# A change to a kernel

A Trainium2 kernel in Tile. Each change is traced through the code before it is run; then its result is given, and at the end why.

## The inputs

The reference program's inputs, by name, type and shape:

~~~text
L0_attn_x: float32 [8, 512, 512]
L0_attn_W_in: float32 [2048, 512]
L0_attn_conv_w: float32 [1024, 1, 4]
L0_attn_conv_b: float32 [1024]
L0_attn_W_x: float32 [33, 1024]
L0_attn_A_log: float32 [1024, 16]
L0_attn_dt_bias: float32 [1024]
L0_attn_out_W: float32 [512, 1024]
L0_attn_D: float32 [1024]
L0_ffn_ln1_w: float32 [512]
L0_ffn_ln2_w: float32 [512]
L0_ffn_Wq: float32 [512, 512]
L0_ffn_Wk: float32 [512, 512]
L0_ffn_Wv: float32 [512, 512]
L0_ffn_Wo: float32 [512, 512]
L0_ffn_A: float32 [512, 16]
L0_ffn_B: float32 [16, 2048]
L0_ffn_W_in_base: float32 [2048, 512]
L0_ffn_W_up_base: float32 [2048, 512]
L0_ffn_W_down: float32 [512, 2048]
~~~

## The kernel

This version passes the check below. Parts that the changes do not touch are left out, as marked.

~~~python
import math
from contextlib import ExitStack
import concourse.bass as bass
import concourse.tile as tile
from concourse import mybir
from concourse._compat import with_exitstack
from concourse.bass import ts
from concourse.masks import make_identity
F32 = mybir.dt.float32
AF = mybir.ActivationFunctionType
ALU = mybir.AluOpType
AX = mybir.AxisListType
PSUM = bass.MemoryType.PSUM
DRAM = bass.MemoryType.DRAM
P = 128
NB = 8
S = 512
DM = 512
KT = DM // P
TT = S // P
DI = 1024
ND = DI // P
NS = 16
NH = 16
HD = DM // NH
HG = NH * HD // P
NF = 2048 // P
R = 16
LN_EPS = 1e-5
RMS_EPS = 1e-6
MOD_SCALE = 0.1
MASKED = -1e30
QD = 32
@with_exitstack
def mamba_gated_ffn_kernel(
# ... lines 36 to 52 left out
    lora_a: bass.AP,
    lora_b: bass.AP,
    w_ffn: bass.AP,
    out: bass.AP,
):
    nc = tc.nc
    const = ctx.enter_context(tc.tile_pool(name="const", bufs=1))
    dram = ctx.enter_context(tc.tile_pool(name="scratch", bufs=1, space=DRAM))
    scr_x = [dram.tile([P, 2 * KT, S], F32, tag=f"scr_x{b}", name=f"scr_x{b}") for b in range(NB)]
    scr_m = [dram.tile([R, S], F32, tag=f"scr_m{b}", name=f"scr_m{b}") for b in range(NB)]
    scr_c = [dram.tile([DI, S], F32, tag=f"scr_c{b}", name=f"scr_c{b}") for b in range(NB)]
    scr_r = [dram.tile([S], F32, tag=f"scr_r{b}", name=f"scr_r{b}") for b in range(NB)]
    scr_a = dram.tile([NS, DI], F32, tag="scr_a", name="scr_a")
    ident = const.tile([P, P], F32, tag="ident", name="ident")
    make_identity(nc, ident)
    stats = const.tile([P, NB, TT, 2], F32, tag="stats", name="stats")
    wp = ctx.enter_context(tc.tile_pool(name="w", bufs=1))
    act = ctx.enter_context(tc.tile_pool(name="act", bufs=2))
    xcp = ctx.enter_context(tc.tile_pool(name="xcp", bufs=2 * ND))
    tmc = ctx.enter_context(tc.tile_pool(name="tmc", bufs=2))
    ps_1 = ctx.enter_context(tc.tile_pool(name="ps_1", bufs=2, space=PSUM))
    ctx.enter_context(tc.manual_schedule())
    banks = {"n": 0, "second": None, "special": None}
    def bank(name):
        if banks["special"]:
            return banks["special"](name)
        banks["n"] += 1
        pool = banks["second"] if banks["second"] and banks["n"] % 2 else ps_1
        return pool.tile([P, 512], F32, tag="mm", name=name)
    xnt, ht = {}, {}
    def load_xn(b):
        xnt[b] = act.tile([P, KT, S], F32, tag="xnt", name=f"xnt_{b}")
        nc.sync.dma_start(xnt[b], scr_x[b][:, :KT, :])
    def load_h(b):
        ht[b] = act.tile([P, KT, S], F32, tag="ht", name=f"ht_{b}", bufs=1)
        nc.sync.dma_start(ht[b], scr_x[b][:, KT:, :])
        modh[b] = act.tile([2 * QD, S], F32, tag="modh", name=f"modh_{b}", bufs=1)
        for i in range(2):
            nc.sync.dma_start(modh[b][i * QD : i * QD + R, :], scr_m[b])
    xc, gates, mlp, modh, spread, ys = {}, {}, {}, {}, {}, {}
    cw = wp.tile([P, ND, 4], F32, tag="cw", name="cw")
    cb = wp.tile([P, ND], F32, tag="cb", name="cb")
    dsk = wp.tile([P, ND], F32, tag="dsk", name="dsk")
    dtb = wp.tile([P, ND], F32, tag="dtb", name="dtb")
    wx = wp.tile([P, ND, 2 * NS + 1], F32, tag="wx", name="wx")
    lob = wp.tile([2 * QD, NF // 2, P], F32, tag="lob", name="lob")
    an = wp.tile([P, ND * 4, 4], F32, tag="an", name="an")
    ones = wp.tile([P, P], F32, tag="ones", name="ones")
    mb = wp.tile([P, 1], F32, tag="mb", name="mb")
    sel = wp.tile([P, 4, QD], F32, tag="sel", name="sel")
    lift = wp.tile([P, 3, P], F32, tag="lift", name="lift")
    parts_p = wp.tile([P, S], F32, tag="parts_p", name="parts_p")
    def constants():
        st = {}
        def loads():
            al = xcp.tile([P, 512], F32, tag="xc", name="al")
            st["al"] = al[:, : ND * NS].rearrange("p (d n) -> p d n", n=NS)
            nc.sync.dma_start(st["al"], a_log)
            for t, src in ((cw, conv_w), (cb, conv_b), (dsk, d_skip), (dtb, dt_bias), (wx, w_x)):
                nc.sync.dma_start(t, src)
            for i in range(2):
                nc.sync.dma_start(
                    lob[i * QD : i * QD + R],
                    lora_b.rearrange("r (f i c) -> i r f c", i=2, c=P)[i],
                )
        def decay_rates():
            for h in range(2):
                ps = bank(f"ps_al_{h}")
                for d in range(4):
                    nc.tensor.transpose(ps[:NS, ts(d, P)], st["al"][:, 4 * h + d, :], ident)
                alt = xcp.tile([P, 512], F32, tag="xc", name=f"alt_{h}")
                nc.vector.tensor_copy(alt[:NS, :], ps[:NS, :])
                nc.sync.dma_start(scr_a[:, ts(h, 512)], alt[:NS, :])
            for n in range(NS):
                nc.sync.dma_start(
                    an[n * 8 : n * 8 + 8], scr_a[n].rearrange("(g c i) -> c g i", c=8, i=4)
                )
            nc.vector.tensor_scalar(cw, cw, 0.5, None, ALU.mult)
            nc.vector.tensor_scalar(cb, cb, 0.5, None, ALU.mult)
            dts = wp.tile([P, 1], F32, tag="dts", name="dts")
            nc.vector.reduce_sum(dts, dtb, axis=AX.X)
            ps = bank("ps_dtb")
            nc.tensor.matmul(ps[:, 0:1], lhsT=ones, rhs=dts, start=True, stop=True)
            nc.vector.tensor_scalar(mb, ps[:, 0:1], 1.0 / DI, None, ALU.mult)
        def lifting():
            nc.gpsimd.memset(parts_p, 0.0)
            nc.gpsimd.memset(lift, 0.0)
            for i, (at, step) in enumerate(((0, -1), (NS, -1), (2 * NS, 0))):
                w = lift[:, i, :].rearrange("p (n c) -> p n c", n=NS)
                for half in range(2):
                    nc.gpsimd.affine_select(
                        out=w, in_=w, pattern=[[step, NS], [0, P // NS]],
                        compare_op=ALU.not_equal, fill=1.0, base=-at - 64 * half,
                        channel_multiplier=1,
                    )
        def selection():
# ... lines 149 to 151 left out
            for i in range(4):
                w = xcp.tile([P, 512], F32, tag="xc", name=f"sel_{i}")
                w = w.rearrange("p (n m) -> p n m", m=QD)
                nc.gpsimd.memset(w, 0.0)
                nc.gpsimd.affine_select(
                    out=w, in_=w, pattern=[[-QD, NS], [-1, QD]], compare_op=ALU.not_equal,
                    fill=1.0, base=i, channel_multiplier=4,
                )
                nc.vector.reduce_sum(sel[:, i, :], w.rearrange("p n m -> p m n"), axis=AX.X)
        return loads, decay_rates, selection
    def in_proj(b, c):
        w = loaded.pop(("win", b, c))
        ps = bank(f"ps_in_{b}_{c}")
        for kt in range(KT):
            nc.tensor.matmul(
                ps, lhsT=w[:, kt, :], rhs=xnt[b][:, kt, :], start=(kt == 0), stop=(kt == KT - 1)
            )
        return ps
    loaded = {}
    def load_win(b, c):
        w = wp.tile([P, KT, P], F32, tag="win", name=f"win_{b}_{c}", bufs=3)
        nc.sync.dma_start(w, w_in[c])
        loaded["win", b, c] = w
    def load_gu(b, f):
        w = wp.tile([P, 2, KT, P], F32, tag="wgu", name=f"wgu_{b}_{f}", bufs=3)
        nc.sync.dma_start(w, w_ffn[f][:, :2])
        loaded["wgu", b, f] = w
    def load_down(b, m, q):
        w = wst.tile([P, NF // 4, P], F32, tag="wd", name=f"wd_{b}_{m}_{q}", bufs=4)
        nc.sync.dma_start(w, w_ffn[ts(q, NF // 4), :, 2, m, :].rearrange("f p c -> p f c"))
        loaded["wd", b, m, q] = w
    def load_out(b, m, q):
        w = wst.tile([P, ND // 2, P], F32, tag="wout", name=f"wout_{b}_{m}_{q}", bufs=3)
        nc.sync.dma_start(w, out_w[:, ts(q, ND // 2), ts(m, P)])
        loaded["wout", b, m, q] = w
    def conv_in(b, d, when=(1, 1, 2, 4)):
        st = {}
        def taps():
            ps = st["ps"]
            acc = st["acc"]
            for k in (2, 1, 0):
                sh = 3 - k
                nc.vector.scalar_tensor_tensor(
                    acc[:, sh:], ps[:, : S - sh], cw[:, d, k : k + 1], acc[:, sh:],
                    ALU.mult, ALU.add,
                )
        def tanh():
            nc.scalar.activation(st["ps"], st["acc"], AF.Tanh)
        def silu():
            t = xcp.tile([P, S], F32, tag="xc", name=f"xc_{b}_{d}")
            nc.vector.scalar_tensor_tensor(t, st["ps"], 1.0, st["acc"], ALU.add, ALU.mult)
            xc[b, d] = t
        def store():
            nc.sync.dma_start(scr_c[b][ts(d, P), :], xc[b, d])
        def run():
            ps = in_proj(b, d)
            acc = tmc.tile([P, S], F32, tag="conv", name=f"conv_{b}_{d}")
            nc.scalar.activation(acc, ps, AF.Identity, bias=cb[:, d : d + 1], scale=cw[:, d, 3:4])
            st.update(ps=ps, acc=acc)
            return list(zip(when, (taps, tanh, silu, store)))
        return [(4, [("win", lambda: load_win(b, d))], run)]
    def z_gate(b, d):
        st = {}
        def gate():
            t = tmp.tile([P, S], F32, tag="z", name=f"z_{b}_{d}", bufs=1)
            nc.vector.scalar_tensor_tensor(t, st["th"], 1.0, st["ps"], ALU.add, ALU.mult)
            gates[b, d] = t
        def run():
            ps = in_proj(b, ND + d)
            th = tmp.tile([P, S], F32, tag="th", name=f"zth_{b}_{d}", bufs=3)
            nc.scalar.activation(th, ps, AF.Tanh, scale=0.5)
            st.update(ps=ps, th=th)
            return [(1, gate)]
        return [(4, [("win", lambda: load_win(b, ND + d))], run)]
    def gate_up(b, fp):
        st = {}
        def product(i, which):
            w = loaded["wgu", b, 2 * fp + i]
            ps = bank(f"ps_gu_{b}_{fp}_{i}_{which}")
            for kt in range(KT):
                nc.tensor.matmul(
                    ps, lhsT=w[:, which, kt, :], rhs=ht[b][:, kt, :],
                    start=(kt == 0), stop=(which == 1 and kt == KT - 1),
                )
            st[i, which] = ps
            return []
        def modulated():
            for i in range(2):
                nc.tensor.matmul(
                    st[i, 0], lhsT=lob[i * QD : i * QD + R, fp, :],
                    rhs=modh[b][i * QD : i * QD + R, :], start=False, stop=True,
                )
            for i in range(2):
                th = tmp.tile([P, S], F32, tag="th", name=f"gth_{b}_{fp}_{i}", bufs=3)
                nc.scalar.activation(th, st[i, 0], AF.Tanh, scale=0.5)
                st["th", i] = th
            return [(1, lambda: gate(0)), (1, lambda: gate(1))]
        def gate(i):
            m = mp.tile([P, S], F32, tag="m", name=f"m_{b}_{2 * fp + i}")
            nc.vector.scalar_tensor_tensor(m, st["th", i], 1.0, st[i, 0], ALU.add, ALU.mult)
            mlp[b, 2 * fp + i] = m
        def up(i):
            m = mlp[b, 2 * fp + i]
            nc.vector.scalar_tensor_tensor(m, m, 0.5, st[i, 1], ALU.mult, ALU.mult)
        def second(i):
            product(i, 1)
            loaded.pop(("wgu", b, 2 * fp + i))
            return [(2, lambda: up(i))]
        return [
            (4, [("wgu", lambda: load_gu(b, 2 * fp))], lambda: product(0, 0)),
            (4, [("wgu", lambda: load_gu(b, 2 * fp + 1))], lambda: product(1, 0)),
            (1, [], modulated),
            (4, [], lambda: second(0)),
            (4, [], lambda: second(1)),
        ]
    silus = {}
    def down_proj(b, m):
        st = {}
        def down(q):
            if q == 0:
                st["acc"] = bank(f"ps_acc_{b}_{m}")
            w = loaded.pop(("wd", b, m, q))
            for j in range(NF // 4):
                f = q * (NF // 4) + j
                nc.tensor.matmul(
                    st["acc"], lhsT=w[:, j, :], rhs=mlp[b, f], start=(f == 0), stop=(f == NF - 1)
                )
            return [(1, residual), (2, product)] if q == 3 else []
        def residual():
            f = tmp.tile([P, S], F32, tag="f", name=f"f_{b}_{m}", bufs=KT + 1)
            nc.vector.tensor_tensor(f, st["acc"], xnt[b][:, m, :], ALU.add)
            nc.scalar.activation(st["acc"], f, AF.Tanh, scale=0.5)
            st["f"] = f
        def product():
            f = st["f"]
            nc.vector.scalar_tensor_tensor(f, st["acc"], 1.0, f, ALU.add, ALU.mult)
            silus[b, m] = f
        return [
            (4, [("wd", lambda q=q: load_down(b, m, q))], lambda q=q: down(q)) for q in range(4)
        ]
    def finish(b, m):
        st = {}
        def out_proj(q):
            if q == 0:
                st["ps"] = bank(f"ps_out_{b}_{m}")
            w = loaded.pop(("wout", b, m, q))
            for d in range(4 * q, 4 * q + 4):
                nc.tensor.matmul(
                    st["ps"], lhsT=w[:, d % 4, :], rhs=xc[b, d], start=(d == 0),
                    stop=(d == ND - 1),
                )
            if q == 1:
                return [(1, product), (3, turn), (5, add), (7, store)]
            return []
        def product():
            f = st["f"] = silus.pop((b, m))
            nc.vector.scalar_tensor_tensor(f, f, 0.5, st["ps"], ALU.mult, ALU.mult)
            xt = tmp.tile([P, S], F32, tag="f", name=f"fx_{b}_{m}", bufs=KT + 1)
            xt = xt.rearrange("p (t c) -> p t c", t=TT)
            nc.sync.dma_start(xt, x[b, :, ts(m, P)].rearrange("(t p) c -> p t c", p=P))
            st["xt"] = xt
        def turn():
            ps = bank(f"ps_turn_{b}_{m}")
            for tt in range(TT):
                nc.tensor.transpose(ps[:, ts(tt, P)], st["f"][:, ts(tt, P)], ident)
            st["pt"] = ps
        def add():
            xt = st["xt"]
            nc.vector.tensor_tensor(
                xt, st["pt"].rearrange("p (t c) -> p t c", t=TT), xt, ALU.add
            )
        def store():
            nc.sync.dma_start(out[b, :, ts(m, P)].rearrange("(t p) c -> p t c", p=P), st["xt"])
        return [
            (4, [("wout", lambda: load_out(b, m, 0))], lambda: out_proj(0)),
            (5, [("wout", lambda: load_out(b, m, 1))], lambda: out_proj(1)),
        ]
    def step_size(b):
        st = {}
        W = 2 * NS + 1
        def project():
            ps = bank(f"ps_p_{b}")
            for d in range(ND):
                at = 64 * (d % 2)
                nc.tensor.matmul(
                    ps[at : at + W, :], lhsT=wx[:, d, :], rhs=xc[b, d], start=(d < 2),
                    stop=(d >= ND - 2),
                )
            def copies():
                for at in (0, 64):
                    nc.scalar.copy(parts_p[at : at + W, :], ps[at : at + W, :])
                st["parts"] = parts_p
            return [(1, copies)]
        def lifted(i, name):
            ps = bank(f"ps_{name}_{b}")
            nc.tensor.matmul(ps, lhsT=lift[:, i, :], rhs=parts_p, start=True, stop=True)
            return ps
        def turned():
            ps = bank(f"ps_v_{b}")
            for tt in range(TT):
                nc.tensor.matmul(
                    ps[:, tt : tt + 1], lhsT=st["parts"][:, ts(tt, P)], rhs=lift[:, 2, 0:1],
                    start=True, stop=True,
                )
            st["v"] = ps[:, :TT]
            return [(1, exponential), (2, logarithm), (3, softplus)]
        def exponential():
            s = tmc.tile([P, 5, TT], F32, tag="sp", name=f"sp_{b}")
            st["sp"] = v, ee, ww, ln, dd = [s[:, i, :] for i in range(5)]
            nc.vector.tensor_scalar(v, st["v"], mb, None, ALU.add)
            nc.scalar.activation(ww, v, AF.Abs)
            nc.scalar.activation(ee, ww, AF.Exp, scale=-1.0)
        def logarithm():
            v, ee, ww, ln, dd = st["sp"]
            nc.vector.tensor_scalar(ww, ee, 1.0, None, ALU.add)
            nc.scalar.activation(ln, ww, AF.Ln)
            nc.vector.tensor_scalar(dd, ww, 1.0, None, ALU.subtract)
            nc.vector.tensor_scalar(ww, dd, 0.0, None, ALU.is_equal)
            nc.vector.tensor_tensor(dd, dd, ww, ALU.add)
            nc.vector.reciprocal(dd, dd)
            nc.vector.tensor_tensor(dd, dd, ee, ALU.mult)
        def softplus():
            v, ee, ww, ln, dd = st["sp"]
            nc.vector.tensor_tensor(ln, ln, ww, ALU.add)
            nc.vector.tensor_tensor(ln, ln, dd, ALU.mult)
            nc.vector.scalar_tensor_tensor(dd, v, 0.0, ln, ALU.max, ALU.add)
            dg = tmc.tile([P, TT, P], F32, tag="conv", name=f"dg_{b}")
            nc.vector.tensor_tensor(
                dg, ident.unsqueeze(1).to_broadcast([P, TT, P]),
                dd.unsqueeze(2).to_broadcast([P, TT, P]), ALU.mult,
            )
            st["dg"] = dg
        def step():
            ps = bank(f"ps_dt_{b}")
            nc.tensor.matmul(
                ps, lhsT=ones, rhs=st["dg"].rearrange("p t c -> p (t c)"), start=True, stop=True
            )
            st["sd"] = act.tile([P, S], F32, tag="dt", name=f"dt_{b}")
            nc.scalar.copy(st["sd"], ps)
            return []
        def output():
            ps = lifted(1, "cc")
            sc = act.tile([P, S], F32, tag="cc", name=f"cc_{b}")
            nc.scalar.copy(sc, ps)
            st["sc"] = sc
            return []
        def input_():
            ps = lifted(0, "bb")
            sb = act.tile([P, S], F32, tag="bb", name=f"bb_{b}")
            def scaled():
                nc.vector.tensor_tensor(sb, ps, st["sd"], ALU.mult)
                spread[b] = (sb, st["sc"], st["sd"])
            return [(1, scaled)]
# ... lines 405 to 408 left out
    STEPS = ND * 8
    TOTAL = NB * STEPS
    xs = {}
    def place(k):
        b, r = divmod(k, STEPS)
        cbk, r = divmod(r, 8)
        ip, j = divmod(r, 4)
        return b, cbk, j, 2 * ip
    def load_scan(k):
        if k >= TOTAL:
            return
        b, cbk, j, i0 = place(k)
        t = scan.tile([P, 2, S], F32, tag="x", name=f"x_{k}")
        r = scr_c[b][cbk * P + j * QD : cbk * P + (j + 1) * QD, :]
        r = r.rearrange("(c i) t -> c (i t)", i=4)[:, i0 * S : (i0 + 2) * S]
        nc.sync.dma_start(t, r.partition_broadcast(NS))
        xs[k] = t
    def decays(k, n):
        if k >= TOTAL:
            return
        b, cbk, j, i0 = place(k)
        g = cbk * NS + j * 4 + i0 + n
        nc.scalar.activation(
            decay[n][:, 1:], spread[b][2][:, 1:], AF.Exp, scale=an[:, g // 4, g % 4 : g % 4 + 1]
        )
    def inputs(k):
# ... lines 435 to 438 left out
        if k % 2 == 0:
            if k % STEPS == 0:
                nc.scalar.copy(dtb_ps, spread[b][0])
            nc.vector.tensor_tensor(t, t, dtb_ps.unsqueeze(1).to_broadcast([P, 2, S]), ALU.mult)
        else:
            nc.gpsimd.tensor_tensor(
                t, t, spread[b][0].unsqueeze(1).to_broadcast([P, 2, S]), ALU.mult
            )
    def scan_half(k, n):
        t = xs[k][:, n, :]
        nc.vector.tensor_tensor_scan(t, decay[n], t, 0.0, ALU.mult, ALU.add)
    def outputs(k):
        b = place(k)[0]
        t = xs[k]
        nc.gpsimd.tensor_tensor(
            t, t, spread[b][1].unsqueeze(1).to_broadcast([P, 2, S]), ALU.mult
        )
    def sum_states(k):
        b, cbk, _, i0 = place(k)
        if i0 == 0:
            ys[b, cbk] = ps_y.tile([P, S], F32, tag="y", name=f"y_{b}_{cbk}")
        y = ys[b, cbk]
        for n in range(2):
            for j in range(4):
                nc.tensor.matmul(
                    y[ts(j, QD), :], lhsT=sel[:, i0 + n, :], rhs=xs[k - 3 + j][:, n, :],
                    start=(i0 + n == 0), stop=(i0 + n == 3),
                )
        for j in range(4):
            xs.pop(k - 3 + j)
        return [(1, lambda: finish_y(b, cbk))] if i0 == 2 else []
    def finish_y(b, d):
        t, y = xc[b, d], ys.pop((b, d))
        nc.vector.scalar_tensor_tensor(y, t, dsk[:, d : d + 1], y, ALU.mult, ALU.add)
        nc.vector.scalar_tensor_tensor(t, y, 0.5, gates.pop((b, d)), ALU.mult, ALU.mult)
    def batch_parts(b):
        pairs = [gate_up(b, fp) for fp in range(NF // 2)]
        convs, sizes = [], ([], [], [], [], [])
        parts = list(pairs[0])
        if 0 < b < NB - 1:
            parts.insert(1, (0, [], lambda: load_xn(b + 1)))
        if b + 1 < NB:
            convs = [conv_in(b + 1, d) for d in range(ND)]
            sizes = step_size(b + 1)
        if b > 0:
            for m in range(KT):
                parts += finish(b - 1, m)
        for i in range(1, NF // 2):
            for _ in range(2 if i == 4 else 1):
                if convs:
                    parts += convs.pop(0)
            parts += pairs[i]
        for m in range(KT):
            down = down_proj(b, m)
            if m == 1:
                parts += sizes[0] + down[:1] + sizes[1] + down[1:]
            elif m == 2:
                parts += down[:2] + sizes[2] + down[2:3] + sizes[3] + down[3:]
            elif m == 3:
                parts += sizes[4] + down
            else:
                parts += down
            if m == 0 and b + 1 < NB:
                parts.append((0, [], lambda: load_h(b + 1)))
        total = sum(p[0] for p in parts) + 4 * ND
        done, out_, z = 0, [], 0
        for p in parts:
            while z < ND and done >= total * (8 * z + 5) / STEPS:
                out_ += z_gate(b, z)
                done += 4
                z += 1
            out_.append(p)
            done += p[0]
        while z < ND:
            out_ += z_gate(b, z)
            z += 1
        return out_
    queue = []
    limits = {"win": 3, "wgu": 3, "wd": 4, "wout": 3}
    held = {}
    state = {"load": 0, "run": 0, "chunk": 0, "units": 0, "wait": False}
    later = {}
    def prefetch():
        while not state["wait"] and state["load"] < min(len(queue), state["run"] + 8):
            for kind, fn in queue[state["load"]][1]:
                if held.get(kind, 0) >= limits[kind] - 1:
                    return
                held[kind] = held.get(kind, 0) + 1
                fn()
            state["load"] += 1
    def run_part():
        prefetch()
        units, loads, fn = queue[state["run"]]
        state["run"] += 1
        for kind, _ in loads:
            held[kind] -= 1
        for delay, f in fn() or []:
            later.setdefault(state["chunk"] + delay, []).append(f)
        prefetch()
        state["units"] += units
        return units
    def next_chunk():
        state["chunk"] += 1
        for f in later.pop(state["chunk"], []):
            f()
    def flush():
        while later:
            next_chunk()
    with ExitStack() as c1:
        wa = c1.enter_context(tc.tile_pool(name="a_w", bufs=1))
        big = c1.enter_context(tc.tile_pool(name="a_big", bufs=2))
        sm = c1.enter_context(tc.tile_pool(name="a_small", bufs=6))
        pp = c1.enter_context(tc.tile_pool(name="a_p", bufs=2))
        ps_s = c1.enter_context(tc.tile_pool(name="a_ps_s", bufs=3, space=PSUM))
        ZW = NH * R + R
        xts = {}
        def load_x(b):
            xts[b] = []
            for tt in range(TT):
                xt = xcp.tile([P, DM], F32, tag="xc", name=f"xt_{b}_{tt}")
                nc.sync.dma_start(xt, x[b, ts(tt, P), :])
                xts[b].append(xt)
        load_x(0)
        ln1 = wa.tile([P, KT], F32, tag="ln1", name="ln1")
        nc.sync.dma_start(ln1, ln1_w)
        wq = wa.tile([P, HG, KT, P], F32, tag="wq", name="wq")
        nc.sync.dma_start(wq, w_q)
        wk = wa.tile([P, HG, KT, P], F32, tag="wk", name="wk")
        nc.sync.dma_start(wk, w_k)
        a_sb = wa.tile([P, KT, R], F32, tag="a_sb", name="a_sb")
        nc.sync.dma_start(a_sb, lora_a)
        wo = pp.tile([P, KT, DM], F32, tag="p3", name="wo", bufs=1)
        nc.sync.dma_start(wo, w_o)
        wv = pp.tile([P, KT, DM], F32, tag="pt0", name="wv", bufs=1)
        nc.sync.dma_start(wv, w_v)
        ln2 = wa.tile([P, KT], F32, tag="ln2", name="ln2")
        nc.sync.dma_start(ln2, ln2_w)
        nc.gpsimd.memset(ones, 1.0)
        eps_ln = wa.tile([P, 1], F32, tag="eps_ln", name="eps_ln")
        nc.vector.memset(eps_ln, LN_EPS)
        eps_rms = wa.tile([P, 1], F32, tag="eps_rms", name="eps_rms")
        nc.vector.memset(eps_rms, RMS_EPS)
        mask = wa.tile([P, P], F32, tag="mask", name="mask")
# ... lines 582 to 587 left out
        for i in range(2):
            z = wa.tile([P, TT, HG, 4, 2 * R], F32, tag=f"z{i}", name=f"z{i}")
            nc.gpsimd.memset(z, 1.0)
            zs.append(z)
        woab = wa.tile([P, HG, 4, R], F32, tag="woab", name="woab")
        nc.gpsimd.memset(woab, 0.0)
        wz = wa.tile([P, KT, ZW], F32, tag="wz", name="wz")
        scale = 1.0 / math.sqrt(HD)
        xnT, rms, norm, qks, probs, pts, outs, has, mos = {}, {}, {}, {}, {}, {}, {}, {}, {}
        def scale_weights(w, by, kt, engine):
            if engine is nc.scalar:
                engine.activation(w[:, :, kt, :], w[:, :, kt, :], AF.Copy, scale=by[:, kt : kt + 1])
            else:
                engine.tensor_scalar(
                    w[:, :, kt, :], w[:, :, kt, :], by[:, kt : kt + 1], None, ALU.mult
                )
        fold = {}
        def fold_output(hg):
            ps = bank(f"ps_woa_{hg}")
            for jt in range(KT):
                nc.tensor.matmul(
                    ps[:, :R], lhsT=wo[:, jt, ts(hg, P)], rhs=a_sb[:, jt, :],
                    start=(jt == 0), stop=(jt == KT - 1),
                )
            for h in range(4):
                nc.vector.tensor_copy(woab[ts(h, HD), hg, h, :], ps[ts(h, HD), :R])
        def turn_values(hg):
            if hg == 0:
                fold["wvt"] = act.tile([P, HG, DM], F32, tag="ht", name="wvt", bufs=1)
            ps = bank(f"ps_wvt_{hg}")
            for kt in range(KT):
                nc.tensor.transpose(ps[:, ts(kt, P)], wv[:, kt, ts(hg, P)], ident)
            nc.scalar.copy(fold["wvt"][:, hg, :], ps)
        def fold_values(i):
            if i == 0:
                t = pp.tile([P, 4, 3 * P], F32, tag="pt1", name="wzt", bufs=1)
# ... lines 624 to 648 left out
        def statistics(b, mv=None, sd=None):
            st = {"mv": mv, "sd": sd}
            def moments(tt):
                if tt == 0:
                    st["mv"] = sm.tile([P, TT, 2], F32, tag="mv", name=f"mv_{b}")
                bn = sm.tile([P, nc.vector.BN_STATS_DIM], F32, tag="bn", name=f"bn_{b}_{tt}")
                nc.vector.bn_stats(out=bn, in_=xts[b][tt])
                nc.vector.bn_aggr(out=st["mv"][:, tt, :], in_=bn)
            def deviation():
                st["sd"] = sm.tile([P, TT], F32, tag="sd", name=f"sd_{b}")
                nc.scalar.activation(st["sd"], st["mv"][:, :, 1], AF.Sqrt, bias=eps_ln)
            def variance():
                mv = st["mv"]
                rstd = stats[:, b, :, 1]
                nc.vector.reciprocal(rstd, st["sd"])
                v2 = sm.tile([P, TT], F32, tag="v2", name=f"v2_{b}")
                nc.vector.tensor_tensor(v2, mv[:, :, 1], rstd, ALU.mult)
                nc.vector.tensor_tensor(v2, v2, rstd, ALU.mult)
                st["v2"] = v2
                nc.vector.tensor_copy(stats[:, b, :, 0], mv[:, :, 0])
                norm[b] = []
            def root():
                st["sd2"] = sm.tile([P, TT], F32, tag="sd2", name=f"sd2_{b}")
                nc.scalar.activation(st["sd2"], st["v2"], AF.Sqrt, bias=eps_rms)
            def ends():
                rs2 = sm.tile([P, TT], F32, tag="rs2", name=f"rs2_{b}")
                nc.vector.reciprocal(rs2, st["sd2"])
                rows = pp.tile([P, S], F32, tag="rms", name=f"rms_{b}")
                rms[b] = (rs2, rows)
                if b == 0:
                    dg = pp.tile([P, S], F32, tag="o_sb", name="dg")
# ... lines 680 to 692 left out
        def first_input():
            st = {}
            mv = sm.tile([P, TT, 2], F32, tag="mv", name="mv_0")
            sd = sm.tile([P, TT], F32, tag="sd", name="sd_0")
            norm[0] = []
            def moments(tt):
                bn = sm.tile([P, nc.vector.BN_STATS_DIM], F32, tag="bn", name=f"bn_0_{tt}")
                nc.vector.bn_stats(out=bn, in_=xts[0][tt])
                nc.vector.bn_aggr(out=mv[:, tt, :], in_=bn)
                nc.scalar.activation(
                    sd[:, tt : tt + 1], mv[:, tt, 1:2], AF.Sqrt, bias=eps_ln
                )
            def turned(tt, deviated):
                if not deviated:
                    nc.vector.reciprocal(stats[:, 0, tt, 1:2], sd[:, tt : tt + 1])
                    nc.vector.tensor_copy(stats[:, 0, tt, 0:1], mv[:, tt, 0:1])
                normalise(0, tt)
                ps = bank(f"ps_x_0_{tt}")
                for kt in range(KT):
                    nc.tensor.transpose(ps[:, ts(kt, P)], norm[0][tt][:, ts(kt, P)], ident)
                nc.scalar.copy(
                    xnT[0][:, :, ts(tt, P)], ps.rearrange("p (k c) -> p k c", k=KT)
                )
            ln1s = wa.tile([P, KT], F32, tag="ln1s", name="ln1s")
# ... lines 717 to 737 left out
        def normalise(b, tt):
            if tt == 0:
                xnT[b] = act.tile([P, KT, S], F32, tag="xnt", name=f"xnT_{b}")
            n = xcp.tile([P, DM], F32, tag="xc", name=f"xn_{b}_{tt}")
            nc.vector.tensor_scalar(
                n, xts[b][tt], stats[:, b, tt, 0:1], stats[:, b, tt, 1:2],
                ALU.subtract, ALU.mult,
            )
            norm[b].append(n)
        def turn(b, kt):
            ps = bank(f"ps_x_{b}_{kt}")
            for tt in range(TT):
                nc.tensor.transpose(ps[:, ts(tt, P)], norm[b][tt][:, ts(kt, P)], ident)
            if kt % 2 == 0:
                nc.vector.tensor_copy(xnT[b][:, kt, :], ps)
            else:
                nc.scalar.copy(xnT[b][:, kt, :], ps)
            if kt == KT - 1:
                nc.sync.dma_start(scr_x[b][:, :KT, :], xnT[b])
        def weigh(b):
            hT = act.tile([P, KT, S], F32, tag="ht", name=f"hT_{b}", bufs=1)
            for kt in range(KT):
                nc.gpsimd.tensor_tensor(hT[:, kt, :], xnT[b][:, kt, :], rms[b][1], ALU.mult)
                nc.gpsimd.tensor_scalar(
                    hT[:, kt, :], hT[:, kt, :], ln2[:, kt : kt + 1], None, ALU.mult
                )
            nc.gpsimd.dma_start(scr_x[b][:, KT:, :], hT)
        def values(b, tt):
# ... lines 766 to 777 left out
            if tt == 0:
                has[b] = sm.tile([P, TT, R], F32, tag="ha", name=f"ha_{b}", bufs=2)
            nc.vector.tensor_scalar(has[b][:, tt, :], ps[:, NH * R : ZW], rs2, None, ALU.mult)
        def query_key(b, hg, nm):
            ps = bank(f"ps_{nm}_{b}_{hg}")
            w = wq if nm == "q" else wk
            for kt in range(KT):
                nc.tensor.matmul(
                    ps, lhsT=w[:, hg, kt, :], rhs=xnT[b][:, kt, :],
                    start=(kt == 0), stop=(kt == KT - 1),
                )
            t = pp.tile([P, S], F32, tag=nm, name=f"{nm}_{b}_{hg}")
            nc.vector.tensor_tensor(t, ps, rms[b][1], ALU.mult)
            qks[b, hg, nm] = t
        def scores(b, hg, qt):
# ... lines 793 to 795 left out
            sc = [ps_s.tile([P, 2, 512], F32, tag="s", name=f"s_{at}_{i}") for i in range(2)]
# ... lines 797 to 801 left out
            mx = [sm.tile([P, 2], F32, tag="mx", name=f"mx_{at}_{i}") for i in range(2)]
# ... lines 803 to 808 left out
            pr = pp.tile([P, 4, w], F32, tag=f"p{qt}", name=f"p_{b}_{hg}_{qt}", bufs=1)
            probs[b, hg, qt] = pr
            def exps(i):
                for n in range(2):
                    nc.scalar.activation(
                        pr[:, 2 * i + n, :], sc[i][:, n, :w], AF.Exp, bias=mx[i][:, n : n + 1]
                    )
            return exps
        def turn_probs(b, hg, kt, qt, engine):
            if qt == kt:
                pts[b, hg, kt] = pp.tile(
# ... lines 820 to 832 left out
        def attend(b, hg):
            ps = bank(f"o_ps_{b}_{hg}")
            for kt in range(TT):
                pt = pts.pop((b, hg, kt))
                for h in range(4):
                    nc.tensor.matmul(
                        ps[ts(h, HD), kt * P :], lhsT=zs[b % 2][:, kt, hg, h, :],
                        rhs=pt[:, h, :], start=(kt == 0), stop=(kt == TT - 1),
                    )
            o_sb = pp.tile([P, S], F32, tag="o_sb", name=f"o_{b}_{hg}")
            nc.scalar.copy(o_sb, ps)
            outs[b, hg] = o_sb
        def divide(b, hg):
# ... lines 846 to 850 left out
            den = sm.tile([P, TT, 4], F32, tag="den", name=f"den_{b}_{hg}")
            nc.vector.reciprocal(den, v[:, :, :, R])
            if hg == 0:
                mos[b] = pp.tile([P, TT, R, NH], F32, tag="mo", name=f"mo_{b}", bufs=1)
# ... lines 855 to 859 left out
        def modulation(b):
            at = sm.tile([P, TT, R], F32, tag="at", name=f"at_{b}", bufs=2)
# ... lines 862 to 864 left out
            def turned():
                ps = bank(f"ps_mod_{b}")
                for tt in range(TT):
                    nc.tensor.transpose(ps[:R, ts(tt, P)], at[:, tt, :], ident)
                mt = tmc.tile([P, S], F32, tag="conv", name=f"mod_t_{b}")[:R, :]
                nc.vector.tensor_copy(mt, ps[:R, :])
                nc.gpsimd.dma_start(scr_m[b], mt)
            return turned
        ORDER = (
# ... lines 874 to 878 left out
        ORDER = tuple(o.split() for o in ORDER)
        FOLLOW = ((3, 4), (4, 4), (2, 2), (3, 4))
        later_a = {}
        clock = [0]
        def piece(fn, *args):
            clock[0] += 1
            for f in later_a.pop(clock[0], []):
                f()
            return fn(*args) if fn else None
        def after(delay, f):
            later_a.setdefault(clock[0] + delay, []).append(f)
# ... lines 890 to 902 left out
        sizes = step_size(0)
        def in_special(get, part):
            def run():
                banks["special"] = get
                r = part[2]()
                banks["special"] = None
                return r
            for delay, f in piece(run) or []:
                after(delay, f)
        def convolution(d):
            pair = ps_s.tile([P, 2, 512], F32, tag="s", name=f"s_conv_{d}")
            when = (2, 7, 9, 11) if d % 2 else (3, 7, 9, 11)
            in_special(lambda name: pair[:, 0, :], conv_in(0, d, when)[0])
            if d + 3 < ND:
                load_win(0, d + 3)
            elif d == ND - 3:
                load_h(0)
            elif d == ND - 1:
                load_xn(1)
                queue.extend(batch_parts(0))
                prefetch()
        def steps_of_time(i):
            pair = ps_s.tile([P, 2, 512], F32, tag="s", name=f"s_steps_{i}")
            in_special(lambda name: pair[:, 0, :], sizes[i][0])
        items = [(b, hg) for b in range(NB) for hg in range(HG)]
        for g in range(len(items)):
# ... lines 929 to 961 left out
            for s in range(TT):
                for w in ORDER[s]:
# ... lines 964 to 986 left out
                    elif todo[w]:
                        f = todo[w].pop(0)
                        if w in ("x", "z"):
                            piece(f)
# ... lines 991 to 995 left out
                if (b, hg, s) in const_steps:
                    const_steps[b, hg, s]()
            assert not any(todo.values())
        last = items[-1]
        spare = {}
        def in_spare(fn, *args):
            i = spare["n"] = spare.get("n", -1) + 1
            pair = ps_s.tile([P, 2, 512], F32, tag="s", name=f"s_spare_{i}")
            def run():
                banks["special"] = lambda name: pair[:, 0, :]
                r = fn(*args)
                banks["special"] = None
                return r
            return piece(run)
        def turns_of_last(*which):
            for w in which:
                piece(turn_probs, *last, int(w[0]), int(w[1]), w[2])
        piece(attend, *items[-2])
        turns_of_last("00a", "01d", "11a")
# ... lines 1015 to 1023 left out
        turns_of_last("23a", "33d")
        state["wait"] = True
        piece(run_part)
        in_spare(attend, *last)
        steps_of_time(4)
        in_spare(divide, *last)
        mod = modulation(NB - 1)
        piece(run_part)
        in_spare(mod)
        while later_a:
            piece(None)
    wst = ctx.enter_context(tc.tile_pool(name="wst", bufs=2))
    mp = ctx.enter_context(tc.tile_pool(name="mp", bufs=NF))
    scan = ctx.enter_context(tc.tile_pool(name="scan", bufs=10))
    tmp = ctx.enter_context(tc.tile_pool(name="tmp", bufs=2))
    banks["second"] = ctx.enter_context(tc.tile_pool(name="ps_2", bufs=2, space=PSUM))
    ps_y = ctx.enter_context(tc.tile_pool(name="ps_y", bufs=1, space=PSUM))
    ps_a = ctx.enter_context(tc.tile_pool(name="ps_a", bufs=1, space=PSUM))
    decay = [ps_a.tile([P, S], F32, tag=f"decay{n}", name=f"decay_{n}") for n in range(2)]
    for n in range(2):
        nc.vector.memset(decay[n][:, 0:1], 0.0)
    dtb_ps = ps_a.tile([P, S], F32, tag="dtb_ps", name="dtb_ps")
    for k in range(4):
        load_scan(k)
    state["wait"] = False
    run_part()
    flush()
# ... lines 1051 to 1053 left out
    bursts = {}
    for b in range(NB):
        n0 = len(queue) if b else 0
        if b:
            queue.extend(batch_parts(b))
        total = sum(p[0] for p in queue[n0:])
        ahead = 0 if b else state["units"]
        done = 0
        total -= ahead
        for s in range(STEPS):
            k = b * STEPS + s
            for c in range(2):
                next_chunk()
                if c == 1 and k in bursts:
                    for delay, f in sum_states(bursts.pop(k)):
                        later.setdefault(state["chunk"] + delay, []).append(f)
                while state["run"] < len(queue) and done < total * (2 * s + c + 1) / (2 * STEPS):
                    done += run_part()
                decays(k + c, 1 - c)
                scan_half(k, c)
# ... lines 1074 to 1078 left out
            inputs(k + 2)
    while bursts:
        k = min(bursts)
        for _ in range(2):
            if state["run"] < len(queue):
                run_part()
            next_chunk()
        for delay, f in sum_states(bursts.pop(k)):
            later.setdefault(state["chunk"] + delay, []).append(f)
        next_chunk()
    for m in range(KT):
        queue.extend(finish(NB - 1, m))
    while state["run"] < len(queue):
        run_part()
        next_chunk()
    flush()
def _laid_out(inputs):
    import numpy as np
    a = {k: np.asarray(v) for k, v in inputs.items()}
    def chunks(w):
        return w.reshape(-1, P, w.shape[1] // P, P).transpose(0, 3, 2, 1)
    def inner(w):
        w = w.reshape(w.shape[0] // P, P, *w.shape[1:])
        return w.transpose(1, 0, *range(2, w.ndim))
    down = a["L0_ffn_W_down"].T.reshape(NF, P, 1, KT, P)
    gate = chunks(a["L0_ffn_W_in_base"])[:, :, None]
    up = chunks(a["L0_ffn_W_up_base"])[:, :, None]
    laid = {
# ... lines 1107 to 1121 left out
        "lora_a": inner(a["L0_ffn_A"]),
        "lora_b": a["L0_ffn_B"],
        "w_ffn": np.concatenate([gate, up, down], axis=2),
    }
    return {k: np.ascontiguousarray(v) for k, v in laid.items()}
def kernel(**inputs):
    import concourse.bacc as bacc
    from concourse.bass_utils import run_bass_kernel_spmd
    nc = bacc.Bacc("TRN2", target_bir_lowering=False, num_devices=1)
    arrays, args = {}, []
    for name, a in _laid_out(inputs).items():
        arrays[f"in_{name}"] = a
        args.append(
            nc.dram_tensor(f"in_{name}", a.shape, mybir.dt.from_np(a.dtype), kind="ExternalInput").ap()
        )
    out = nc.dram_tensor("out_0", (NB, S, DM), F32, kind="ExternalOutput").ap()
# ... lines 1138 to 1142 left out
~~~

## The check

Each version is built for the chip and then run in the instruction-level simulator with its race detector on. The run must end, and the outputs must be finite and agree with the reference within bounds. A version can fail by a data race, a semaphore race, a deadlock, NaN or inf, wrong values, a read of memory that it has not written, or a refusal by the build. The simulator fills memory that was never written with NaN and refuses most reads of bytes that still belong to an earlier tile. Tile gives a tile its slot at its first write; tiles of one tag take their slots in the order in which the code first writes them, while other ready work may be reordered; a deadlock over slots is found when the kernel is built.

## Change 1, to the kernel above

~~~diff
--- before.py
+++ after.py
@@ -86,8 +86,8 @@
     def load_h(b):
         ht[b] = act.tile([P, KT, S], F32, tag="ht", name=f"ht_{b}", bufs=1)
         nc.sync.dma_start(ht[b], scr_x[b][:, KT:, :])
-        modh[b] = act.tile([2 * QD, S], F32, tag="modh", name=f"modh_{b}", bufs=1)
-        for i in range(2):
+        modh[b] = act.tile([4 * QD, S], F32, tag="modh", name=f"modh_{b}", bufs=1)
+        for i in range(4):
             nc.sync.dma_start(modh[b][i * QD : i * QD + R, :], scr_m[b])
     xc, gates, mlp, modh, spread, ys = {}, {}, {}, {}, {}, {}
     cw = wp.tile([P, ND, 4], F32, tag="cw", name="cw")
@@ -95,7 +95,7 @@
     dsk = wp.tile([P, ND], F32, tag="dsk", name="dsk")
     dtb = wp.tile([P, ND], F32, tag="dtb", name="dtb")
     wx = wp.tile([P, ND, 2 * NS + 1], F32, tag="wx", name="wx")
-    lob = wp.tile([2 * QD, NF // 2, P], F32, tag="lob", name="lob")
+    lob = wp.tile([4 * QD, NF // 4, P], F32, tag="lob", name="lob")
     an = wp.tile([P, ND * 4, 4], F32, tag="an", name="an")
     ones = wp.tile([P, P], F32, tag="ones", name="ones")
     mb = wp.tile([P, 1], F32, tag="mb", name="mb")
@@ -110,10 +110,10 @@
             nc.sync.dma_start(st["al"], a_log)
             for t, src in ((cw, conv_w), (cb, conv_b), (dsk, d_skip), (dtb, dt_bias), (wx, w_x)):
                 nc.sync.dma_start(t, src)
-            for i in range(2):
+            for i in range(4):
                 nc.sync.dma_start(
                     lob[i * QD : i * QD + R],
-                    lora_b.rearrange("r (f i c) -> i r f c", i=2, c=P)[i],
+                    lora_b.rearrange("r (f i c) -> i r f c", i=4, c=P)[i],
                 )
         def decay_rates():
             for h in range(2):
@@ -172,10 +172,10 @@
         w = wp.tile([P, KT, P], F32, tag="win", name=f"win_{b}_{c}", bufs=3)
         nc.sync.dma_start(w, w_in[c])
         loaded["win", b, c] = w
-    def load_gu(b, f):
-        w = wp.tile([P, 2, KT, P], F32, tag="wgu", name=f"wgu_{b}_{f}", bufs=3)
-        nc.sync.dma_start(w, w_ffn[f][:, :2])
-        loaded["wgu", b, f] = w
+    def load_gu(b, f, which):
+        w = wp.tile([P, KT, P], F32, tag="wgu", name=f"wgu_{b}_{f}_{which}", bufs=6)
+        nc.sync.dma_start(w, w_ffn[f][:, which])
+        loaded["wgu", b, f, which] = w
     def load_down(b, m, q):
         w = wst.tile([P, NF // 4, P], F32, tag="wd", name=f"wd_{b}_{m}_{q}", bufs=4)
         nc.sync.dma_start(w, w_ffn[ts(q, NF // 4), :, 2, m, :].rearrange("f p c -> p f c"))
@@ -223,47 +223,54 @@
             st.update(ps=ps, th=th)
             return [(1, gate)]
         return [(4, [("win", lambda: load_win(b, ND + d))], run)]
-    def gate_up(b, fp):
+    def gate_up(b, fq):
         st = {}
-        def product(i, which):
-            w = loaded["wgu", b, 2 * fp + i]
-            ps = bank(f"ps_gu_{b}_{fp}_{i}_{which}")
-            for kt in range(KT):
+        def product(i, which, kts):
+            if kts[0] == 0:
+                st[i, which] = bank(f"ps_gu_{b}_{fq}_{i}_{which}")
+            w = loaded["wgu", b, 4 * fq + i, which]
+            for kt in kts:
                 nc.tensor.matmul(
-                    ps, lhsT=w[:, which, kt, :], rhs=ht[b][:, kt, :],
-                    start=(kt == 0), stop=(which == 1 and kt == KT - 1),
-                )
-            st[i, which] = ps
+                    st[i, which], lhsT=w[:, kt, :], rhs=ht[b][:, kt, :], start=(kt == 0),
+                    stop=(kt == KT - 1 and (which == 1 or i == 3)),
+                )
+            if kts[-1] == KT - 1:
+                loaded.pop(("wgu", b, 4 * fq + i, which))
             return []
-        def modulated():
-            for i in range(2):
+        def last():
+            product(3, 0, range(1))
+            for i in range(4):
                 nc.tensor.matmul(
-                    st[i, 0], lhsT=lob[i * QD : i * QD + R, fp, :],
-                    rhs=modh[b][i * QD : i * QD + R, :], start=False, stop=True,
-                )
-            for i in range(2):
-                th = tmp.tile([P, S], F32, tag="th", name=f"gth_{b}_{fp}_{i}", bufs=3)
-                nc.scalar.activation(th, st[i, 0], AF.Tanh, scale=0.5)
-                st["th", i] = th
-            return [(1, lambda: gate(0)), (1, lambda: gate(1))]
+                    st[i, 0], lhsT=lob[i * QD : i * QD + R, fq, :],
+                    rhs=modh[b][i * QD : i * QD + R, :], start=False, stop=(i < 3),
+                )
+            product(3, 0, range(1, KT))
+            tanh(0)
+            tanh(1)
+            return [
+                (1, lambda: gate(0)), (1, lambda: tanh(2)), (2, lambda: gate(1)),
+                (2, lambda: tanh(3)), (3, lambda: gate(2)), (4, lambda: gate(3)),
+            ]
+        def tanh(i):
+            th = tmp.tile([P, S], F32, tag="th", name=f"gth_{b}_{fq}_{i}", bufs=3)
+            nc.scalar.activation(th, st[i, 0], AF.Tanh, scale=0.5)
+            st["th", i] = th
         def gate(i):
-            m = mp.tile([P, S], F32, tag="m", name=f"m_{b}_{2 * fp + i}")
+            m = mp.tile([P, S], F32, tag="m", name=f"m_{b}_{4 * fq + i}")
             nc.vector.scalar_tensor_tensor(m, st["th", i], 1.0, st[i, 0], ALU.add, ALU.mult)
-            mlp[b, 2 * fp + i] = m
+            mlp[b, 4 * fq + i] = m
         def up(i):
-            m = mlp[b, 2 * fp + i]
+            m = mlp[b, 4 * fq + i]
             nc.vector.scalar_tensor_tensor(m, m, 0.5, st[i, 1], ALU.mult, ALU.mult)
         def second(i):
-            product(i, 1)
-            loaded.pop(("wgu", b, 2 * fp + i))
+            product(i, 1, range(KT))
             return [(2, lambda: up(i))]
-        return [
-            (4, [("wgu", lambda: load_gu(b, 2 * fp))], lambda: product(0, 0)),
-            (4, [("wgu", lambda: load_gu(b, 2 * fp + 1))], lambda: product(1, 0)),
-            (1, [], modulated),
-            (4, [], lambda: second(0)),
-            (4, [], lambda: second(1)),
-        ]
+        def part(i, which, units, fn):
+            p = units, [("wgu", lambda: load_gu(b, 4 * fq + i, which))], fn
+            return p + ("glued",) if which == 0 and i > 0 else p
+        gates = [part(i, 0, 4, lambda i=i: product(i, 0, range(KT))) for i in range(3)]
+        gates.append(part(3, 0, 5, last))
+        return gates, [part(i, 1, 4, lambda i=i: second(i)) for i in range(4)]
     silus = {}
     def down_proj(b, m):
         st = {}
@@ -301,7 +308,7 @@
                     stop=(d == ND - 1),
                 )
             if q == 1:
-                return [(1, product), (3, turn), (5, add), (7, store)]
+                return [(1, product)]
             return []
         def product():
             f = st["f"] = silus.pop((b, m))
@@ -315,6 +322,7 @@
             for tt in range(TT):
                 nc.tensor.transpose(ps[:, ts(tt, P)], st["f"][:, ts(tt, P)], ident)
             st["pt"] = ps
+            return [(2, add), (4, store)]
         def add():
             xt = st["xt"]
             nc.vector.tensor_tensor(
@@ -324,8 +332,8 @@
             nc.sync.dma_start(out[b, :, ts(m, P)].rearrange("(t p) c -> p t c", p=P), st["xt"])
         return [
             (4, [("wout", lambda: load_out(b, m, 0))], lambda: out_proj(0)),
-            (5, [("wout", lambda: load_out(b, m, 1))], lambda: out_proj(1)),
-        ]
+            (4, [("wout", lambda: load_out(b, m, 1))], lambda: out_proj(1)),
+        ], (1, [], turn)
     def step_size(b):
         st = {}
         W = 2 * NS + 1
@@ -472,22 +480,26 @@
         nc.vector.scalar_tensor_tensor(y, t, dsk[:, d : d + 1], y, ALU.mult, ALU.add)
         nc.vector.scalar_tensor_tensor(t, y, 0.5, gates.pop((b, d)), ALU.mult, ALU.mult)
     def batch_parts(b):
-        pairs = [gate_up(b, fp) for fp in range(NF // 2)]
-        convs, sizes = [], ([], [], [], [], [])
-        parts = list(pairs[0])
+        quads = [gate_up(b, fq) for fq in range(NF // 4)]
+        sizes = ([], [], [], [], [])
+        parts = quads[0][0] + quads[0][1]
         if 0 < b < NB - 1:
             parts.insert(1, (0, [], lambda: load_xn(b + 1)))
+        convs = [[]] * ND
         if b + 1 < NB:
             convs = [conv_in(b + 1, d) for d in range(ND)]
             sizes = step_size(b + 1)
         if b > 0:
-            for m in range(KT):
-                parts += finish(b - 1, m)
-        for i in range(1, NF // 2):
-            for _ in range(2 if i == 4 else 1):
-                if convs:
-                    parts += convs.pop(0)
-            parts += pairs[i]
+            done = [finish(b - 1, m) for m in range(KT)]
+            parts += done[0][0] + done[1][0] + [done[0][1]] + done[2][0] + [done[1][1]]
+            parts += convs[0] + done[3][0] + [done[2][1]] + convs[1]
+            turns = [done[3][1]]
+        else:
+            parts += convs[0] + convs[1]
+            turns = []
+        parts += quads[1][0] + turns + convs[2] + quads[1][1] + convs[3] + convs[4]
+        parts += quads[2][0] + convs[5] + quads[2][1] + convs[6]
+        parts += quads[3][0] + convs[7] + quads[3][1]
         for m in range(KT):
             down = down_proj(b, m)
             if m == 1:
@@ -503,7 +515,7 @@
         total = sum(p[0] for p in parts) + 4 * ND
         done, out_, z = 0, [], 0
         for p in parts:
-            while z < ND and done >= total * (8 * z + 5) / STEPS:
+            while z < ND and done >= total * (8 * z + 5) / STEPS and not p[3:]:
                 out_ += z_gate(b, z)
                 done += 4
                 z += 1
@@ -514,7 +526,7 @@
             z += 1
         return out_
     queue = []
-    limits = {"win": 3, "wgu": 3, "wd": 4, "wout": 3}
+    limits = {"win": 3, "wgu": 6, "wd": 4, "wout": 3}
     held = {}
     state = {"load": 0, "run": 0, "chunk": 0, "units": 0, "wait": False}
     later = {}
@@ -528,7 +540,7 @@
             state["load"] += 1
     def run_part():
         prefetch()
-        units, loads, fn = queue[state["run"]]
+        units, loads, fn = queue[state["run"]][:3]
         state["run"] += 1
         for kind, _ in loads:
             held[kind] -= 1
@@ -1086,8 +1098,9 @@
         for delay, f in sum_states(bursts.pop(k)):
             later.setdefault(state["chunk"] + delay, []).append(f)
         next_chunk()
-    for m in range(KT):
-        queue.extend(finish(NB - 1, m))
+    done = [finish(NB - 1, m) for m in range(KT)]
+    queue.extend(done[0][0] + done[1][0] + [done[0][1]] + done[2][0] + [done[1][1]])
+    queue.extend(done[3][0] + [done[2][1], done[3][1]])
     while state["run"] < len(queue):
         run_part()
         next_chunk()
~~~

### Trace

**Step 1. The hunks.**
- `load_h`: `modh` becomes 128 partitions, filled at 0/32/64/96 by four DMAs.
- `lob`: `[128, NF // 4, P]`, filled by four DMAs from `lora_b` with `i=4`.
- `load_gu`: one tile per `which`, tag `wgu`, `[P, KT, P]`, bufs 6 instead of 3 double tiles.
- `gate_up`: four gate products, then `last`, so four PSUM tiles of tag `mm` are open together; tanhs and gates are spread over chunks; parts carry a "glued" mark.
- `finish`: `turn` becomes its own part, returning `add` and `store`.
- `batch_parts`: new order; convs[0] now precedes the last out projection; glued parts stop a z insertion.
- `limits["wgu"]` is 6; `run_part` slices `[:3]`; the kernel tail reorders `finish`.

**Step 2. `modh` and `lob`.** Is the layout right? `"r (f i c) -> i r f c"` with 2048 columns, c=128, i=4 gives f=4, so `lob[i*32 : i*32+16, fq, :]` holds chunk 4*fq+i, which is the index used by `mlp[b, 4 * fq + i]`. Rows 16..31 of each group stay unwritten, but the matmuls read only `i * QD : i * QD + R`. Operands start at 0/32/64/96; the Trainium skill's TensorE page allows row tiles at exactly those partitions. `lob` shrinks from 4096 to 2048 bytes per partition and `modh` stays 2048.

**Step 3. `wgu`.** Six slots of 2048 bytes equal three of 4096. Prefetch stops at `held >= 5`. `last` calls `product(3, 0, range(1))`, which ends at kt=0 and does not pop, then `range(1, KT)`, which pops at kt=3. The weight is therefore present for both calls. `w_ffn[f][:, which]` is `[P, KT, P]`, matching the tile. In phase A entries 0 to 5 are loaded before `state["wait"] = True`, enough for the first parts.

**Step 4. Accumulation flags.** For i<3 the product starts at kt=0 with no stop, and the `lob` matmul stops. For i=3 the order is kt=0 with start, `lob` without stop, then kt=1..3 with the stop at kt=3. Each group has its own bank, so no start clears another group's bits. The four row tiles go to four distinct banks. The values close here.

**Step 5. `turn` as a part, and tag `f`.** `f` has 5 slots: f_0..f_3 and fx_0 fill them. `product(1)` runs one chunk after the second part of done[1], so fx_1's DMA is written in the code before turn 0 runs. Does that cycle? Turn 0 is on TensorE and needs only f_0, written by `product(0)`, plus a bank. Nothing it needs sits behind fx_1 on the sync queue. The same holds for fx_2 with turn 1 and fx_3 with turn 2. This is a stall, not a cycle.

**Step 6. convs[0] before done[3].** `xc` has 16 slots, and `silu` for `xc[b+1, 0]` needs the slot of `xc[b-1, 0]`, last read by `out_proj(0)` of m=3. `silu` can be issued on VectorE before that part. The part's bank was last used four allocations earlier, by the m=2 accumulator or later, whose reader `product(2)` precedes `silu` on VectorE. No loop forms.

**Step 7. Glued z gates.** Could `gates.pop((b, d))` come before the gate? In the last batch the total is 264. z=4 is due at 152.6, but the glued parts move it to unit 168, which runs at chunk 81 of the batch (step 40, c=1). The sum for d=4 cannot precede that chunk, because its last scan is at step 39, c=1. Whether it lands there or later depends on the omitted lines that fill `bursts`, so this stays open and carries no verdict.

**Step 8. Steady-state `mm` banks.** Once `ps_2` exists, `bank` alternates two pools of two slots, so allocation n needs n-2 or n-4 released. The four gate products take n..n+3, and nothing allocates between them because of the glue. Allocation n+4 comes two chunks after `last`, with gate(0) issued at +1. Mid-run this fits, with every slot used.

**Step 9. The first quad, which straddles the phases.** Does it also find four slots? In phase A `banks["second"]` is None, so `bank` gives only `ps_1`, bufs=2. The two printed calls `piece(run_part)` are outside `in_spare`, so `special` is None. They run queue entries 0 and 1: `product(0, 0)` and `product(1, 0)`. No more can have run in phase A before the change: the third old part, `modulated`, uses `tmp`, which is created only afterwards. So `st[0, 0]` and `st[1, 0]` occupy both `ps_1` slots.

**Step 10. What releases them.** Formerly the next `run_part()` was `modulated`, which allocates no bank; its `flush()` issued both gates, and both slots came free. Now that call is `product(2, 0)`, which returns `[]`, so `flush()` issues no gate. The following part is `last`, whose first line is `product(3, 0, range(1))`, and this calls `bank` again.

**Step 11. The pools taken.** The line is `pool = banks["second"] if banks["second"] and banks["n"] % 2 else ps_1`. `product(2, 0)` and `product(3, 0)` get consecutive values of `banks["n"]` unless an omitted line calls `bank` between; the printed parts do not. One value is even, so one of the two tiles comes from `ps_1`. If n is odd first, product 2 gets `ps_2` and product 3 asks `ps_1`; otherwise product 2 itself asks `ps_1`.

**Step 12. The wait.** That first matmul needs `st[0, 0]` or `st[1, 0]` released. Their last readers are `tanh(i)` and `gate(i)`, which need the `lob` matmuls. Those are issued in `last` after `product(3, 0, range(1))`, so on TensorE they stand behind the matmul that waits. MATMULs start and complete in program order, as the Trainium skill's TensorE page states. Could the scheduler lift the `lob` matmul of i=0 ahead? Its data would allow it, but `tc.manual_schedule()` is entered at the top, and the code depends on its own issue order. With TensorE kept in code order, the cycle is closed: matmul, slot, gate, `lob` matmul, back to the first matmul.

**Step 13. Weighing.** Layouts, flags, weights and steady-state banks hold. The possible early pop in step 7 depends on unseen lines. The shortage in steps 9 to 12 arises in batch 0 for either parity of `banks["n"]`: four accumulators are needed, two already fill `ps_1`, and a third is asked of it. The forecast is a slot deadlock found at build, with the only escape a scheduler that reorders TensorE despite the manual schedule.

Verdict before the run: it deadlocks (chance of passing: 12 in 100).

### Result

The version deadlocked.

~~~text
DeadlockException: Deadlock detected!
Tile ps_gu_0_0_2_0_7229 (needed by I-7230, InstMatmult from kernel.py::233) is waiting for a slot of tag 'mm' of pool 'ps_1' (bufs=2); all of that tag's slots are held by ps_gu_0_0_0_0_7130, ps_gu_0_0_1_0_7173.
Tile wgu_0_4_0_7298 (needed by I-7299, InstDMACopy from kernel.py::177) is waiting for a slot of tag 'wgu' of pool 'w' (bufs=6); all of that tag's slots are held by wgu_0_0_1_6878, wgu_0_1_1_7225, wgu_0_2_0_6874, wgu_0_2_1_7227, wgu_0_3_0_6876, wgu_0_3_1_7234.
If the tiles on a line above must be live at the same time, raise bufs= for their tag or give some of them another tag.
  line 1151, in kernel: with tile.TileContext(nc) as tc:
~~~

## Trying a fix

Steps 9 to 12 found it: ps_gu_0_0_2_0 waits for ps_1 (bufs=2), held by ps_gu_0_0_0_0 and ps_gu_0_0_1_0. The wgu_0_4_0 line only follows, its six slots awaiting later products. Products 2 and 3 both need ps_2; a parity flip would move only the shortage.

~~~diff
--- before.py
+++ after.py
@@ -1059,5 +1059,8 @@
         load_scan(k)
     state["wait"] = False
+    banks["special"] = lambda name: banks["second"].tile([P, 512], F32, tag="mm", name=name)
     run_part()
+    banks["special"] = None
+    banks["n"] = 0
     flush()
     inputs(0)
~~~

Product 2 goes to ps_2, and with n reset to 0 product 3 gets n = 1, the other ps_2 slot. The lob matmuls then follow without a wait. The next allocation asks ps_1, freed by gate(0); the one after asks ps_2, freed by gate(2), whose inputs stand earlier on TensorE. The build reached the context's exit, so no early gates.pop occurred. A later cycle on the sync queue or a hidden race remains the risk, and looks small. Chance of passing: 83 in 100.

The patched version passed the check.

The run confirms that batch 0's first quad now finds four slots; the patched version was not run on a chip. The patch cures the fault for the check and keeps every hunk of the change: only the pool choice at the phase change differs. The redirect and `banks["n"] = 0` were not tested alone. That product 3 gets n = 1 rests on the left-out lines 1051 to 1053 calling no `bank`. The statement before the run, "its six slots awaiting later products", is false of one slot: `wgu_0_2_0` belongs to the blocked product 2 itself.

## Why change 1 failed

The rule: a tile may wait for a slot only if everything that releases the slot can run without the waiting instruction and without what follows it on its own engine. It comes from slot counting and from TensorE's code order under `tc.manual_schedule()`. Before the change these lines were protected because the third part was `modulated`, which calls no `bank` and whose gates `flush()` issued.

On a chip. The build stops while the instructions are being ordered, so no program exists and nothing reaches a chip.

The trace in hindsight. Steps 9 to 12 decided it, and they hold. Step 1 misstates the code, without effect on the forecast: it puts four gate products before `last`, where the code has three and the fourth is inside `last`. Step 11 left open which product asks `ps_1`; the message shows product 2. Step 12's reliance on `tc.manual_schedule()` keeping TensorE in code order is borne out by the deadlock. Step 9 counted only the printed `piece(run_part)` calls beside left-out lines; the message's two holders confirm the count. Step 7's possible early `gates.pop` is not a second fault in the event: the patched version keeps those glued parts and that pop unchanged, and it passed.

To carry over. When a change keeps more PSUM accumulators open before the first release, count the slots per pool at the point where the pool choice switches, including the tiles opened under the earlier choice and the counter's value there.
